# Decoder layer with delta-rule attention, selective scan and mixture of experts

A Trainium2 kernel in raw Bass, and a series of changes to it. Each change is traced through the code, then its result is given.

At build time `Plan.play` list-schedules every operation into one list per engine, and each engine block then walks its own `order[...]` list and calls the matching function. PSUM is shared as eight banks whose uses are numbered in `turns`: a writer waits on `s_free`, and a reader waits on `s_full`. The state-space part runs 32 steps: SP broadcasts a row pair into the ring `bc`, ACT supplies `dA`, a product fills a slot of the ring `hst`, the DVE scans it in place and scales it, and PE sums the states into PSUM through an identity matmul. Four batches of attention alternate between two buffer sets indexed by `x = b % 2`. Expert weights are split by ACT and Pool into a high and a low part, stored to `scr_w` and fetched again into `w_ring`; explicit semaphores order all of this across engines and DMAs.

## The inputs

The reference program's inputs, by name, type and shape:

~~~text
x: float32 [4, 256, 256]
ctx_1024: float32 [4, 256, 128]
L0_attn_Wq: float32 [256, 256]
L0_attn_Wk: float32 [256, 256]
L0_attn_Wv: float32 [256, 256]
L0_attn_Wb: float32 [256, 16]
L0_attn_o_norm_weight: float32 [16]
L0_attn_Wo: float32 [256, 256]
L0_xattn_in_proj_w: float32 [256, 128]
L0_xattn_conv_w: float32 [256, 4]
L0_xattn_conv_b: float32 [256]
L0_xattn_x_proj_w: float32 [40, 256]
L0_xattn_dt_proj_w: float32 [256, 8]
L0_xattn_dt_proj_b: float32 [256]
L0_xattn_A_log: float32 [256, 16]
L0_xattn_D: float32 [256]
L0_ffn_shared_w1: float32 [2, 256, 176]
L0_ffn_shared_b1: float32 [2, 176]
L0_ffn_shared_w2: float32 [2, 176, 256]
L0_ffn_shared_b2: float32 [2, 256]
L0_ffn_routed_w1: float32 [16, 256, 176]
L0_ffn_routed_b1: float32 [16, 176]
L0_ffn_routed_w2: float32 [16, 176, 256]
L0_ffn_routed_b2: float32 [16, 256]
L0_ffn_centroids: float32 [16, 256]
L0_ffn_bias: float32 [16]
~~~

## The kernel

This version passes the check below. Parts that the changes do not touch are left out, as marked.

~~~python
from contextlib import ExitStack
import concourse.bass as bass
from concourse import mybir
F32 = mybir.dt.float32
BF16 = mybir.dt.bfloat16
F32R = mybir.dt.float32r
ALU = mybir.AluOpType
ACT = mybir.ActivationFunctionType
AX_X = mybir.AxisListType.X
P = 128
B, L, D = 4, 256, 256
T = B * L
KT = D // P
H, DH = 16, 16
HH = P // DH
C = 16
NC = L // C
W3 = 3 * C
CH = NC // 2
CLO = 2
BL = 2 * L
GB = 2
GT_ = GB * L
NG = B // GB
DM, DS, DC, DR = 128, 16, 4, 8
DI = 2 * DM
LP = L + DC - 1
NE, NSH, KR, DFF = 16, 2, 4, 176
NX = NE + NSH
FT = -(-NX * DFF // P)
FP = FT * P
EPS = 1e-5
LN2 = 0.6931471805599453
SCALE_LOG2 = 20
LN_EXP = "natural_log_exp_and_others"
HT = 2
TP = HT * DH
NT = P // TP
C_ID, C_BLK, C_E, C_MA, C_MP, C_BIAS = 0, 128, 256, 272, 288, 304
C_HM = C_BIAS + 6
C_HN = C_HM + HT
C_HE = C_HN + HT
BI_ONE, BI_EPS, BI_K, BI_Q, BI_TINY, BI_LESS = range(6)
C_ALL = C_HE + HT * C
TILE_K, TILE_KT, TILE_T, TILE_W = range(4)
TILE_U, TILE_S, TILE_G = TILE_K, TILE_KT, TILE_T
NREC = NC - 2
NITER = NG * DS
MID = 2
GATE_PARTS = 8
NT2 = NG * FT
HC = C // 2
PAD = C * C + C
NWS = 2
FREE = NSH * DFF // P
NHC = 4
RING = 8
HOP = 0.15
NBC = 5
BLOCK, FETCH = 256, 3.75
BEGIN = {1: ("act", "kn"), 2: ("pe", "UW1"), 3: ("dve", "solve2"), "dt": ("dve", "P3"), "scan": ("dve", "qn")}
AHEAD = {("attention", 0): -10, ("attention", 1): -10, ("attention", 3): 230, ("experts", 0): 40, ("experts", 1): -160, ("middle", 0): 240, ("middle", 1): 50, ("ssm", 0): 10}
SSM = ("decay0", "decay1", "dbu", "scan", "add", "padd", "sum", "bc")
MIDDLE = ("gate", "yT", "ynorm", "x3T", "split", *(f"gates{part}" for part in range(GATE_PARTS)))
EXPERTS = ("hid", "relu", "mul", "lo", "out", "wload")
OTHER = ("xe", "conv", "silu", "wb", "b", "beta_st", "dt_rows", "dtlo", "rows", "zero", "dt", "wraw", "whi", "wlo", "wst", "y_out", "sel",
         "b2", "fin", "nst", "nap", "outs")
def stage(name, i):
    if name in SSM:
        return "ssm", i // DS
    if name in MIDDLE:
        return "middle", i
    if name in EXPERTS:
        return "experts", i // FT
    return ("else", 0) if name in OTHER else ("attention", i)
class Plan:
    def __init__(self):
        self.ops, self.turns, self.ins = {}, {}, {}
        self.order = {e: [] for e in ("pe", "act", "dve", "pool", "sp")}
    def op(self, engine, name, which, us, after=(), takes=(), frees=(), lag=0.0, ins=0):
        key = (engine, name, which)
        self.ops[key] = (us, lag, [a for a in after if a], list(takes), list(frees))
        self.ins[key] = ins
        return key
    def play(self, fixed, begin):
        users, way = {k: [] for k in self.ops}, {}
# ... lines 87 to 106 left out
        def choice(k):
            at = max([done[a] + HOP * (a[0] != k[0]) for a in self.ops[k][2]] + [engine[k[0]]])
            banks = []
            for key in self.ops[k][3]:
                name = key[0]
                if name in fixed:
                    b = fixed[name](key)
                    at = max(at, bank_at[b])
                else:
                    free = [b for b in sorted(ring) if b not in banks]
                    b = min(free, key=lambda b: bank_at[b])
                    at = max(at, bank_at[b])
                banks.append(b)
            return at, banks
        while open_:
            ways = {k: choice(k) for k in open_}
            k = min(open_, key=lambda k: (ways[k][0], -way[k] - AHEAD.get(stage(*k[1:]), 0)))
            at, banks = ways[k]
            us, lag, _, takes, frees = self.ops[k]
            open_.remove(k)
            self.order[k[0]].append(k[1:])
            now, left_ins = at + (us if not self.ins[k] else 0.0), self.ins[k]
            while left_ins:
                n = min(left_ins, BLOCK - in_block)
                now += us * n / self.ins[k]
                in_block += n
# ... lines 133 to 142 left out
            for key in frees:
                if key[0] == "bank":
                    ring.add(key[1])
                    bank_at[key[1]] = done[k]
                else:
                    bank_at[self.turns[key][0]] = done[k]
            for n in users[k]:
                left[n] -= 1
                if not left[n]:
                    open_.append(n)
        self.done = done
def attention(op, b, on, wo):
    if b in BEGIN:
        on = [*on, (*BEGIN[b], b - 1)]
    k = op("pe", "k", b, 1.9, on, takes=[("k", b)], ins=16)
    vt = op("dve", "vt", b, .8, [("act", "v", b), *([("pe", "UW1", b - 2)] if b >= 2 else [])])
    beta = op("sp", "beta", b, 2.0, [("sp", "beta_st", 0), *([("dve", "solve2", b - 2)] if b >= 2 else [])], lag=3.0)
    k = op("act", "k", b, .7, [k])
    ssk = op("pe", "ssk", b, 1.2, [k], takes=[("ssk", b)], ins=8)
    r = op("act", "kn", b, 1.5, [ssk, *wo], frees=[("ssk", b)])
    kn = op("dve", "kn", b, .8, [r], frees=[("k", b)])
    q = op("pe", "q", b, 1.9, [ssk], takes=[("q", b)], ins=16)
    q = op("act", "q", b, .7, [q, r])
    ssq = op("pe", "ssq", b, 1.2, [q], takes=[("ssq", b)], ins=8)
    qn = op("act", "qn", b, 1.5, [ssq, kn], frees=[("ssq", b)])
    qn = op("dve", "qn", b, .8, [qn], frees=[("q", b)])
    tile_k = op("act", "tile_k", b, 1.4, [kn])
    p, d, a = tile_k, qn, None
    for w in range(4):
        p = op("pe", f"P{w}", b, 1.5, [p, qn], takes=[(f"P{w}", b)], ins=128)
        d = op("dve", f"P{w}", b, .65, [p, d, beta])
        a = op("act", f"P{w}", b, .95, [d, a], frees=[(f"P{w}", b)])
    s = op("dve", "solve0", b, 7.5, [d])
    s = op("dve", "solve1", b, 6.4, [s])
    s = op("dve", "solve2", b, 1.9, [s, beta])
    tile_t = op("act", "tile_t", b, 1.4, [s])
    uw, w_, u_, gq, h_ = [], [], [], [], []
    for c in range(2):
        uw.append(op("pe", f"UW{c}", b, 1.9, [tile_t, a, vt, *uw], takes=[(f"UW{c}", b)], ins=256))
    for c in range(2):
        w_.append(op("dve", f"UW{c}", b, .9, [uw[c], *w_]))
        u_.append(op("act", f"UW{c}", b, .45, [w_[c], *u_], frees=[(f"UW{c}", b)]))
        p = op("pe", f"GQ{c}", b, 1.5, [w_[c], *gq], takes=[(f"GQ{c}", b)], ins=256)
        gq.append(op("dve", f"GQ{c}", b, 1.4, [p], frees=[(f"GQ{c}", b)]))
        h_.append(op("pe", f"H{c}", b, 1.4, [u_[c], *h_], takes=[(f"H{c}", b)], ins=256 if c == 0 else 224))
    tile_u = op("act", "tile_u", b, 1.4, [u_[1]])
    s = op("act", "H0", b, .25, [h_[0]])
    tile_s, base, o = [], [], []
    for c in range(1, NREC + 1):
        p = op("pe", f"S{c}", b, .4, [s, gq[c // CH], h_[c // CH]], ins=32)
        s = op("act", f"S{c}", b, .25, [p], frees=[(f"H{c // CH}", b)] * (c in (CH - 1, NREC)))
        if c in (CH - 1, NREC):
            tile_s.append(op("act", f"tile_s{c // CH}", b, .85, [s, h_[c // CH]]))
    for c in range(4):
        base.append(op("pe", f"base{c}", b, 1.05, [tile_u, *base], takes=[("O", b)] * (c == 0), ins=128))
    for c in range(2):
        o.append(op("pe", f"O{c}", b, 1.6, [base[3], tile_s[c], gq[1], *o], ins=224 + 32 * c))
    o = op("act", "O1", b, 1.25, [o[1]], frees=[("O", b)])
    ms = op("pe", "ms", b, 1.2, [o], takes=[("ms", b)])
    ms = op("act", "ms", b, 1.4, [ms], frees=[("ms", b)])
    on = op("dve", "on", b, .9, [ms])
    wo = op("pe", "wo", b, 2.0, [on], takes=[("wo", b)], ins=16)
    ln = op("dve", "ln", b, 2.1, [wo], frees=[("wo", b)])
    ln = op("act", "ln", b, .6, [ln])
    return on, wo, op("dve", "lnorm", b, 1.0, [ln])
def work():
# ... lines 209 to 225 left out
    beta = op("act", "b", 0, 3.8, [p, *v, silu[1]], frees=[("b", 0), ("b", 1)])
    op("sp", "beta_st", 0, .6, [beta], lag=2.6)
    dt = op("pe", "dt_rows", 0, 6.7, silu, takes=[("xdbl", 0), ("xdbl", 1)])
    dtlo = op("act", "dtlo", 0, 1.8, [dt, beta])
    rows = op("dve", "rows", 0, 1.4, [dtlo], frees=[("xdbl", 0), ("xdbl", 1)])
    kept = op("sp", "rows", 0, .3, [rows], lag=2.6)
    zero = op("dve", "zero", 0, .5, [rows])
    pe_, act_, dve_ = dtlo, dtlo, rows
    for et in range(2):
        pe_ = op("pe", "dt", et, 2.0, [pe_, (*BEGIN["dt"], 0)], takes=[("dt", et, 0), ("dt", et, 1)])
        act_ = op("act", "dt", et, 7.3, [pe_, dve_] if et else [pe_], frees=[("dt", et, 0), ("dt", et, 1)])
        dve_ = op("pool", "dt", et, 10.4, [act_, kept])
    staged = []
    for g in range(FT):
        r = op("sp", "wraw", g, .3, [staged[g - NWS][1] if g >= NWS else None, ("dve", "dbu", g)], lag=3.5)
        h = op("act", "whi", g, .62, [r])
        lo = op("pool", "wlo", g, 1.3, [h])
        staged.append((lo, op("sp", "wst", g, .3, [lo], lag=4.0)))
    on, wo, lnorm = {}, {}, {}
    for b in range(B):
        on[b], wo[b], lnorm[b] = attention(op, b, [on[b - 2]] if b >= 2 else [eye], [wo[b - 2]] if b >= 2 else [])
    decay, add, scan, dbu, sums, y_out = None, {}, {}, {}, {}, []
    for i in range(NITER):
        th, n = divmod(i, DS)
        bc = op("sp", "bc", i, .3, [kept, dbu.get(i - NBC), add.get(i - NBC)], lag=4.5)
        decay = op("act", "decay0", i, .75, [dve_, zero, scan.get(i - 2), decay])
        decay = op("act", "decay1", i, .75, [decay])
        dbu[i] = op("dve", "dbu", i, 1.1, [bc, dve_, sums.get(i - NHC)])
        scan[i] = op("dve", "scan", i, 2.35, [decay, dbu[i], (*BEGIN["scan"], 0) if i == 0 else None])
        add[i] = op("dve", "add", i, 1.1, [scan[i], bc])
        sums[i] = op("pe", "sum", i, 2.05, [add[i], sums.get(i - 1), *(y_out if n == 0 else [])],
                     takes=[("ysum", th, 0), ("ysum", th, 1)] * (n == 0), ins=8)
        if n == DS - 1:
            y_out = [op("dve", "y_out", th, 1.7, [sums[i], dve_],
                        frees=[("bank", 2), ("bank", 3)] if th == NG - 1 else [("ysum", th, 0), ("ysum", th, 1)])]
            y_done = y_out[0]
            if th == 0:
                y_first = y_done
    chain_end = [on[2], on[3]]
    sel = op("sp", "sel", 0, 1.0, [*chain_end, *[s[1] for s in staged[-NWS:]]], lag=4.0)
    outs, rel, lo_, hid, loads = {}, {}, {}, {}, {}
    normed, seq, out_seq = None, None, None
    mid_done = {}
    for th in range(NG):
        a = op("act", "gate", th, 3.9, [y_first if th == 0 else y_done, lnorm[2 * th], lnorm[2 * th + 1]])
        d = op("dve", "gate", th, 1.7, [a])
        p = op("pe", "yT", th, 2.0, [d], takes=[("yT", th, 0), ("yT", th, 1)])
        d = op("dve", "yT", th, 3.8, [p, normed], frees=[("yT", th, 0), ("yT", th, 1)])
        a = op("act", "yT", th, .6, [d])
        normed = d = op("dve", "ynorm", th, 2.0, [a])
# ... lines 276 to 308 left out
PLAN = work()
def decoder_layer(nc, x_tok_d, x_t_d, ctx_t_d, wqkvb_d, onorm_d, wo_d, inproj_d, convw_d, convb_d, xproj_d,
# ... lines 311 to 314 left out
    scr_w = nc.dram_tensor("scr_w", (FT, P, 2, 2 * D), F32).ap()
    scr_x = nc.dram_tensor("scr_x", (2 * DS, T), F32).ap()
    scr_b = nc.dram_tensor("scr_b", (B, HH, BL), F32).ap()
    with ExitStack() as ctx:
        def sb(name, shape, dt=F32):
            return ctx.enter_context(nc.sbuf_tensor(name, shape, dt))
        def sem(name):
            return ctx.enter_context(nc.semaphore(name))
        def sems(name, n=2):
            return [sem(f"{name}{i}") for i in range(n)]
        bank = [ctx.enter_context(nc.psum_tensor(f"bank{i}", [P, 512], F32)) for i in range(8)]
# ... lines 326 to 365 left out
        def sb_of_layer(name, shape, dt=F32):
            return layer.enter_context(nc.sbuf_tensor(name, shape, dt))
# ... lines 368 to 379 left out
        b2 = sb_of_layer("b2", [NX, D])
        def w1_tile(i, part, kt):
            return w_ring[:, i % RING, part, P * kt:P * kt + P]
        def w2_tile(i, part):
            return w_ring[:, i % RING, part, D:2 * D]
        ident = const[:, C_ID:C_ID + P]
# ... lines 386 to 392 left out
        def bias_col(i):
            return const[:, C_BIAS + i:C_BIAS + i + 1]
# ... lines 395 to 404 left out
        def hcn(t):
            return t.rearrange("p (h c n) -> p h c n", h=2, c=NC)
        def hjn(t):
            return t.rearrange("p (h c n) -> p h c n", h=2, c=CH)
        def hcg(x):
            return tiles[x][TILE_K][:, :, :, :, :, :].rearrange("p a h c g n -> p (a h c) g n").rearrange("p (h c) g n -> p h c g n", h=2)
        def csn(t):
            return t.rearrange("p (c q) -> p c q", c=CLO)[:, :, 0:C * C].rearrange("p c (s n) -> p c s n", s=C)
        def flat(t):
            return t[:, :, :, :].rearrange("p h c n -> p (h c n)")
# ... lines 415 to 442 left out
        s_sp = sem("s_sp")
        s_spf = sem("s_spf")
        s_delta = sem("s_delta")
        s_du = sem("s_du")
        s_act = sem("s_act")
        s_dve = sem("s_dve")
        s_dA0 = sem("s_dA0")
        s_dA = sem("s_dA")
        s_scan = sem("s_scan")
        s_hc = sem("s_hc")
        s_summed = sem("s_summed")
        s_yout = sem("s_yout")
        s_rec = sems("s_rec")
        s_sig = sem("s_sig")
        s_bst = sem("s_bst")
        s_pool = sem("s_pool")
        s_eye = sem("s_eye")
        s_beta = sems("s_beta")
        s_binst = sems("s_binst")
        s_v = sem("s_v")
# ... lines 463 to 500 left out
        LD_SSM, LD_C, LD_ATT, LD_SEL = 8 * 16, 3 * 16, 3 * 16, 2 * 16
        def part(name):
            return slice(CH * int(name[-1]), CH * int(name[-1]) + CH)
        @block.sync
        def _(sp):
            def load(dst, src, s):
                sp.dma_start(dst, src).then_inc(s, 16)
# ... lines 508 to 521 left out
            def read(key):
                b_, n = turns[key]
                sp.wait_ge(s_full[b_], n + 1)
            def keep_beta():
                sp.wait_ge(s_sig, NG)
                for th in range(NG):
                    for half in range(2):
                        sp.dma_start(scr_b[GB * th:GB * th + GB, :, L * half:L * half + L].rearrange("b h l -> h b l"),
                                     at_g[th][HH * half:HH * half + HH, :].rearrange("h (b l) -> h b l", b=GB)).then_inc(s_bst, 16)
# ... lines 531 to 542 left out
            def keep_rows():
                sp.wait_ge(s_rows, NG)
                sp.dma_start(scr_x, rows).then_inc(s_xkept, 16)
            def spread_rows(i):
                th, n = divmod(i, DS)
                if i == 0:
                    sp.wait_ge(s_xkept, 16)
                    sp.wait_ge(s_u, 2)
                if i >= NBC:
                    sp.wait_ge(s_hc, i - NBC + 1)
                sp.dma_start(bc[:, i % NBC, :, :],
                             scr_x.rearrange("(k n) t -> n k t", k=2)[n, :, GT_ * th:GT_ * th + GT_].partition_broadcast(P)).then_inc(s_bc[i % NBC], 16)
            def fetch_raw(g):
                if g >= NWS:
                    sp.wait_ge(s_kept[g % NWS], 16 * (g // NWS))
                sp.dma_start(w_hl[g % NWS][:, 1, :].bitcast(F32), w12_d[g]).then_inc(s_raw[g % NWS], 16)
            def keep(g):
                sp.wait_ge(s_wlo, g + 1)
                sp.dma_start(scr_w[g], w_hl[g % NWS][:, :, :].bitcast(F32)).then_inc(s_kept[g % NWS], 16)
            def fetch(i):
                if i == 0:
                    for s in range(NWS):
                        sp.wait_ge(s_kept[s], 16 * ((FT - 1 - s) // NWS + 1))
                if i < RING:
                    read(("O", B - 2))
                    read(("O", B - 1))
                    for x in range(2):
                        sp.wait_ge(s_on[x], 2)
                else:
                    sp.wait_ge(s_hguse, i - RING + 1)
                sp.dma_start(w_ring[:, i % RING, :, :].bitcast(F32), scr_w[i % FT]).then_inc(s_wld[i % RING], 16)
            def fetch_sel():
                for s in range(NWS):
                    sp.wait_ge(s_kept[s], 16 * ((FT - 1 - s) // NWS + 1))
                for x in range(2):
                    sp.wait_ge(s_on[x], 2)
                load(sel[:, :], sel_d, s_ld_sel)
                load(b2[:, :], b2_d, s_ld_sel)
            def give_out(th):
                for n in range(4 * th, 4 * th + 4):
                    sp.wait_ge(s_last, n + 1)
                    sp.dma_start(out_d[P * n:P * (n + 1), :], xres[:, n, :]).then_inc(s_out, 16)
            for name, which in order["sp"]:
# ... lines 586 to 605 left out
        def _(pool):
            pool.memset(xpad[:, :, :, 0:DC - 1], 0.0).then_inc(s_pad, 1)
            pool.dma_start(dskip[:, :], dskip_d).then_inc(s_ld_small, 16)
            pool.dma_start(onorm[:, :], onorm_d).then_inc(s_ld_small, 16)
            pool.dma_start(b1[:, :], b1_d).then_inc(s_ld_small, 16)
            pool.dma_start(cent[:, :, :], cent_d.rearrange("(k p) e -> p k e", p=P)).then_inc(s_ld_small, 16)
            pool.dma_start(ebias[:, :], ebias_d.rearrange("(a e) -> a e", a=1).partition_broadcast(P)).then_inc(s_ld_small, 16)
            chain = [0]
            def link(ins):
                chain[0] += 1
                ins.then_inc(s_pool, 1)
                pool.wait_ge(s_pool, chain[0])
            def softplus(et):
                pool.wait_ge(s_sp, et + 1)
                link(pool.tensor_tensor(sp_w, sp_w, sp_z, ALU.subtract))
                link(pool.tensor_tensor(sp_l, sp_l, sp_w, ALU.subtract))
                link(pool.tensor_tensor(delta[:, et, :], delta[:, et, :], sp_l, ALU.add))
                pool.nop().then_inc(s_spf, 1)
                pool.nop().then_inc(s_delta, 1)
                if et == 0:
                    pool.wait_ge(s_xkept, 16)
                pool.tensor_tensor(du[:, et, :], delta[:, et, :], u[:, et, :], ALU.mult).then_inc(s_du, 1)
            def split_lo(g):
                pool.wait_ge(s_whi, g + 1)
                w = w_hl[g % NWS]
                pool.tensor_tensor(w[:, 1, :], w[:, 1, :].bitcast(F32), w[:, 0, :], ALU.subtract).then_inc(s_wlo, 1)
            def hidden_lo(i):
                pool.wait_ge(s_hghi, i + 1)
                pool.tensor_tensor(hg_lo[i % 2][:, :], hrel[:, i % 2, :], hg_hi[i % 2][:, :], ALU.subtract).then_inc(s_hglo, 1)
            for name, which in order["pool"]:
                if name == "dt":
                    softplus(which)
                elif name == "wlo":
                    split_lo(which)
                elif name == "lo":
                    hidden_lo(which)
        @block.tensor
        def _(pe):
            def fill(key):
                b_, n = turns[key]
                if n:
                    pe.wait_ge(s_free[b_], n)
                return bank[b_]
            def filled(key, mm):
                mm.then_inc(s_full[turns[key][0]], 1)
            def conv_input(i):
                et, th = divmod(i, 2)
                pe.wait_ge(s_ld_ssm, LD_SSM)
                k = ("xe", i)
                filled(k, pe.matmul(fill(k)[:, :], inproj[:, P * et:P * et + P],
                                    ctxT[:, GT_ * th:GT_ * th + GT_], start=True, stop=True))
            def dt_rows():
                pe.wait_ge(s_u, 2)
                for th in range(NG):
# ... lines 660 to 674 left out
            def dt_all(et):
                pe.wait_ge(s_dtlo, NG)
                for th in range(NG):
                    k = ("dt", et, th)
                    filled(k, pe.matmul(fill(k)[:, :], dtproj[96:96 + DR, P * et:P * et + P],
                                        dtlo[96:96 + DR, GT_ * th:GT_ * th + GT_], start=True, stop=True))
            def sum_states(i):
                th, n = divmod(i, DS)
                pe.wait_ge(s_hc, i + 1)
                for et in range(2):
                    k = ("ysum", th, et)
                    o = fill(k) if n == 0 else bank[turns[k][0]]
                    mm = pe.matmul(o[:, :], ident, hst[i % NHC][:, GT_ * et:GT_ * et + GT_], start=(n == 0), stop=(n == DS - 1))
                    if n == DS - 1:
                        filled(k, mm)
                if n < DS - 1:
                    mm.then_inc(s_summed, 1)
            def products(o, at, x, k, half, c, moving, start, stop):
                for t in range(NT):
                    r = slice(TP * t, TP * t + TP)
                    w = hcg(x)[r, half, c, :, :] if k == TILE_K else tiles[x][k][r, c // CH, half, c % CH, :, :]
                    mm = pe.matmul(o[r, at], w.rearrange("p g n -> p (g n)"), moving[r],
                                   start=start, stop=stop, skip_group_check=True)
                return mm
# ... lines 699 to 822 left out
            def x3_columns(th):
                for n in range(2):
# ... lines 825 to 831 left out
                    filled(k, mm)
            def gates(th, part):
                if part == 0:
                    if th == 0:
# ... lines 836 to 870 left out
            def out_bank(th, tt):
                return bank[turns[("out", th, tt // 2)][0]][:, D * (tt % 2):D * (tt % 2) + D]
# ... lines 873 to 887 left out
            def output_bias(th):
                for tt in range(4):
                    mm = pe.matmul(out_bank(th, tt), gT[th][0:NX, P * tt:P * tt + P], b2[:, :], start=False, stop=True,
                                   skip_group_check=True)
                    if tt % 2:
                        filled(("out", th, tt // 2), mm)
# ... lines 894 to 919 left out
        def _(act):
            chain = [0]
            def link(ins):
                chain[0] += 1
                ins.then_inc(s_act, 1)
                act.wait_ge(s_act, chain[0])
            def take(key):
                b_, n = turns[key]
                act.wait_ge(s_full[b_], n + 1)
                return bank[b_]
            def free(key):
                act.nop().then_inc(s_free[turns[key][0]], 1)
            def signal(ins, s, count, key):
                ins.then_inc(s, 1)
                act.wait_ge(s, count)
                free(key)
            def conv_rows(i):
                et, th = divmod(i, 2)
                k = ("xe", i)
                o = take(k)
                link(act.activation(xpad[:, et, GB * th:GB * th + GB, DC - 1:LP],
                                    o[:, :].rearrange("p (b l) -> p b l", b=GB), ACT.Copy))
                free(k)
                act.nop().then_inc(s_xpad, 1)
            def betas():
                for th in range(NG):
                    k = ("b", th)
                    signal(act.activation(at_g[th][0:H, :], take(k)[0:H, :], ACT.Sigmoid), s_sig, th + 1, k)
                nc.scalar.preload_act_table_set(LN_EXP)
            def silu(et):
                act.wait_ge(s_conv, et + 1)
                act.activation(u[:, et, :], u[:, et, :], ACT.Silu).then_inc(s_u, 1)
            def dt_rows():
                link(act.activation(negA[:, :, :], alog[:, :, :], ACT.Exp))
                link(act.activation(negA[:, :, :], negA[:, :, :], ACT.Copy, scale=-1.0))
                for th in range(NG):
                    o = take(("xdbl", th))
                    act.activation(dtlo[96:96 + DR, GT_ * th:GT_ * th + GT_], o[96:96 + DR, :], ACT.Copy).then_inc(s_dtlo, 1)
            def softplus(et):
                if et:
                    act.wait_ge(s_spf, et)
                for th in range(NG):
                    k = ("dt", et, th)
                    o = take(k)
                    c_ = slice(GT_ * th, GT_ * th + GT_)
                    act.activation(delta[:, et, c_], o[:, :], ACT.Relu, bias=dtb[:, et:et + 1])
                    link(act.activation(sp_l[:, c_], o[:, :], ACT.Abs, bias=dtb[:, et:et + 1]))
                    free(k)
                link(act.activation(sp_z, sp_l, ACT.Exp, scale=-1.0))
                link(act.activation(sp_w, sp_z, ACT.Identity, bias=bias_col(BI_ONE)))
                link(act.activation(sp_l, sp_w, ACT.Ln))
                act.activation(sp_w, sp_w, ACT.Identity, bias=bias_col(BI_LESS)).then_inc(s_sp, 1)
            def decays(i, et):
                th, n = divmod(i, DS)
                if i >= 2:
                    act.wait_ge(s_scan, i - 1)
                else:
                    act.wait_ge(s_delta, 2)
# ... lines 978 to 981 left out
            def spread(x, kind, src, done):
                for g in range(HT):
                    act.activation(tiles[x][kind][:, :, :, :, g, :], hcn(src[:, :]).rearrange("p h (a c) n -> p a h c n", a=2), ACT.Copy,
                                   scale=head_mask[:, g:g + 1]).then_inc(done[x], 1)
            def step(name, b):
# ... lines 987 to 995 left out
                if name in ("kn", "qn"):
# ... lines 997 to 1005 left out
                    act.activation(r, r, ACT.Exp, scale=-0.5,
                                   bias=bias_col(BI_Q if name == "qn" else BI_K)).then_inc(s_rs[x], 1)
                if name == "tile_k":
                    act.wait_ge(s_k[x], n + 1)
# ... lines 1010 to 1068 left out
            def rstd(g):
                norms[g] += 1
                act.wait_ge(s_var[g], norms[g])
                link(act.activation(ln_r[g][:, :], ln_mv[g][:, :, 1], ACT.Ln, bias=bias_col(BI_EPS)))
                act.activation(ln_r[g][:, :], ln_r[g][:, :], ACT.Exp, scale=-0.5).then_inc(s_rstd[g], 1)
            def gate(th):
                act.wait_ge(s_yout, 2 * (th + 1))
                for bb in range(GB):
                    b = GB * th + bb
                    act.wait_ge(s_x2[b], 2)
                    act.activation(delta[:, :, L * b:L * b + L], xres[:, 2 * b:2 * b + 2, :], ACT.Silu).then_inc(s_z, 1)
                nc.scalar.preload_act_table_set(LN_EXP)
            def x3_columns(th):
                for n in range(2):
                    k = ("x3T", th, n)
                    o = take(k)[:, :].rearrange("p (k t) -> p k t", k=KT)
                    at = GT_ * th + L * n
                    signal(act.activation(xT[:, :, at:at + L], o, ACT.Copy),
                           s_x3T, 2 * th + n + 1, k)
            def split_x3(th):
                act.activation(x_hl[th][:, 0, :, :], xT[:, :, GT_ * th:GT_ * th + GT_], ACT.Copy).then_inc(s_xhi, 1)
            def gates(th, part):
                if part == 0:
                    if th == 0:
# ... lines 1093 to 1100 left out
            def split_hi(g):
                act.wait_ge(s_raw[g % NWS], 16 * (g // NWS + 1))
                w = w_hl[g % NWS]
                act.activation(w[:, 0, :], w[:, 1, :].bitcast(F32), ACT.Copy).then_inc(s_whi, 1)
            def hidden_relu(i):
                k = ("h", i)
                o = take(k)
                if i >= 2:
                    act.wait_ge(s_hglo, i - 1)
                signal(act.activation(hrel[:, i % 2, :], o[:, :], ACT.Relu, bias=b1[:, i % FT:i % FT + 1]),
                       s_rel, i + 1, k)
# ... lines 1112 to 1141 left out
        def _(dve):
            chain = [0]
            def link(ins):
                chain[0] += 1
                ins.then_inc(s_dve, 1)
                dve.wait_ge(s_dve, chain[0])
            def take(key):
                b_, n = turns[key]
                dve.wait_ge(s_full[b_], n + 1)
                return bank[b_]
            def free(key):
                dve.nop().then_inc(s_free[turns[key][0]], 1)
            def signal(ins, s, count, key):
                ins.then_inc(s, 1)
                dve.wait_ge(s, count)
                free(key)
# ... lines 1158 to 1172 left out
            def norm_apply(g, first, tiles, done):
                dve.wait_ge(s_rstd[g], norms[g])
                for tt in range(tiles):
                    dve.tensor_scalar(xres[:, first + tt, :], xres[:, first + tt, :], ln_mv[g][:, tt, 0:1],
                                      ln_r[g][:, tt:tt + 1], ALU.subtract, ALU.mult).then_inc(done, 1)
            def conv(et):
                dve.wait_ge(s_ld_ssm, LD_SSM)
                dve.wait_ge(s_pad, 1)
# ... lines 1181 to 1189 left out
            def constants():
                dve.wait_ge(s_ld_c, LD_C)
                for x in range(2):
                    dve.tensor_copy(qke[x][:, :, :, 2 * C:W3].rearrange("p h c n -> p (h c) n"),
                                    eye16.unsqueeze(1).broadcast_to([P, 2 * NC, C])).then_inc(s_eye, 1)
            def row_copies():
                for th in range(NG):
                    k = ("xdbl", th)
                    o = take(k)
                    dve.wait_ge(s_dtlo, th + 1)
                    signal(dve.tensor_copy(rows[:, GT_ * th:GT_ * th + GT_], o[0:2 * DS, :]), s_rows, th + 1, k)
            def begin():
                for k in range(2):
                    v = dA[:, k, :].rearrange("p (n l) -> p n l", l=L)[:, :, 0:1]
                    dve.memset(v, 0.0).then_inc(s_dA0, 1)
                dve.wait_ge(s_dA0, 2)
            def inputs(i):
                th = i // DS
                if i == 0:
                    dve.wait_ge(s_du, 2)
                dve.wait_ge(s_bc[i % NBC], 16 * (i // NBC + 1))
                if i >= NHC:
                    last, n = divmod(i - NHC, DS)
                    if n < DS - 1:
                        dve.wait_ge(s_summed, i - NHC + 1 - last)
                    else:
                        for et in range(2):
                            take(("ysum", last, et))
                link(dve.tensor_tensor(hst[i % NHC].rearrange("p (e t) -> p e t", e=2), du[:, :, GT_ * th:GT_ * th + GT_],
                                       bc[:, i % NBC, 0, :].unsqueeze(1).broadcast_to([P, 2, GT_]), ALU.mult))
            def scan(i):
                dve.wait_ge(s_dA, 2 * (i + 1))
                h = hst[i % NHC]
                link(dve.tensor_tensor_scan(h, dA[:, i % 2, :], h, 0.0, ALU.mult, ALU.add))
                dve.nop().then_inc(s_scan, 1)
            def add_states(i):
                h = hst[i % NHC].rearrange("p (e t) -> p e t", e=2)
                link(dve.tensor_tensor(h, h, bc[:, i % NBC, 1, :].unsqueeze(1).broadcast_to([P, 2, GT_]), ALU.mult))
                dve.nop().then_inc(s_hc, 1)
            def y_out(th):
                if th == 0:
                    dve.wait_ge(s_ld_small, 80)
                c_ = slice(GT_ * th, GT_ * th + GT_)
                for et in range(2):
                    k = ("ysum", th, et)
                    o = take(k)
                    signal(dve.scalar_tensor_tensor(out=u[:, et, c_], in0=u[:, et, c_], scalar=dskip[:, et:et + 1],
                                                    in1=o[:, :], op0=ALU.mult, op1=ALU.add), s_yout, 2 * th + et + 1, k)
            def solve(b, stage):
                x, n = b % 2, b // 2
                a_c, t_c = csn(a_own[x][:, :]), csn(tt_s[x][:, :])
                two = [tmp_o[x][:, :].rearrange("p (s t r) -> p s t r", s=HC, t=HC), sq[x][:, :].rearrange("p (s t r) -> p s t r", s=HC, t=HC)]
                def block(t, i, j):
                    return t[:, :, HC * i:HC * i + HC, HC * j:HC * j + HC]
# ... lines 1244 to 1258 left out
                if stage == 1:
                    y = block(a_c, 1, 0)
                    for left, right, to, sign in ((block(a_c, 0, 1), block(t_c, 1, 1), y, False),
                                                  (block(t_c, 0, 0), y, block(t_c, 0, 1), True)):
                        for c in range(CLO):
                            dve.tensor_tensor(two[c], left[:, c, :, :].unsqueeze(2).broadcast_to([P, HC, HC, HC]),
                                              right[:, c, :, :].rearrange("p r t -> p t r").unsqueeze(1).broadcast_to([P, HC, HC, HC]),
                                              ALU.mult).then_inc(s_dve, 1)
                        for c in range(CLO):
                            chain[0] += 1
# ... lines 1269 to 1273 left out
                if stage == 2:
                    dve.wait_ge(s_binst[x], 16 * (HH // 2) * (n + 1))
                    bt = binst[x][:, :].rearrange("p (c j) -> p j c", c=CLO).unsqueeze(3).broadcast_to([P, C, CLO, C])
                    t_j = t_c.rearrange("p c j t -> p j c t")
                    link(dve.tensor_tensor(t_j, t_j, bt, ALU.mult))
                    dve.transpose(at_g[x][:, :].rearrange("p (h c t) -> p t h c", h=2, c=NC),
                                  t_c.rearrange("p g j t -> p t g j")).then_inc(s_turned[x], 1)
            def step(name, b):
                x, n = b % 2, b // 2
                k = (name, b)
                if name == "vt":
                    dve.wait_ge(s_v, v_order.index(b) + 1)
                    if n:
                        take(("UW1", b - 2))
                    dve.transpose(vkp[x][:, :, :, 0:C].rearrange("p h c n -> p c h n"),
                                  v_w[b][:, :].rearrange("p (c h n) -> p c h n", c=NC, h=2)).then_inc(s_vc[x], 1)
                if name in ("kn", "qn"):
                    is_q = name == "qn"
                    k = (name[0], b)
                    o = take(k)
                    dve.wait_ge(s_rs[x], 2 * n + 1 + is_q)
                    if is_q and n == 0:
                        dve.wait_ge(s_eye, 2)
# ... lines 1297 to 1301 left out
                if name[0] == "P":
# ... lines 1303 to 1305 left out
                    dve.tensor_tensor(vkp[x][:, half, cs, 2 * C:W3], o[:, :, 0:C],
                                      mask_p.unsqueeze(1).broadcast_to([P, CH, C]), ALU.mult).then_inc(s_dve, 1)
                    chain[0] += 1
                    dve.wait_ge(s_beta[x], 16 * HH * (n + 1))
                    dve.tensor_tensor(hcn(at_g[x][:, :])[:, half, cs, :], o[:, :, C:2 * C],
                                      hcn(beta_kc[x][:, :])[:, half, cs, :], ALU.mult).then_inc(s_at[x], 1)
                if name[:5] == "solve":
                    solve(b, int(name[5]))
                if name[:2] == "UW":
                    o = take(k)[:, :].rearrange("p (m n) -> p m n", m=NC)[:, :, C:2 * C]
                    dve.tensor_tensor(tiles[x][TILE_W][:, int(name[2]), :, :, :, :].rearrange("p h c g n -> p (h c) g n"),
                                      o.unsqueeze(2).broadcast_to([P, NC, HT, C]),
                                      head_mask.unsqueeze(1).unsqueeze(3).broadcast_to([P, NC, HT, C]), ALU.mult).then_inc(s_tile_w[x], 1)
                if name[:2] == "GQ":
                    o = hjn(take(k)[:, :])
                    for g in range(HT):
                        dve.scalar_tensor_tensor(out=tiles[x][TILE_G][:, int(name[2]), :, :, g, :].rearrange("p h c n -> p (h c) n"),
                                                 in0=o[:, :, :, 0:C].rearrange("p h c n -> p (h c) n"), scalar=head_minus[:, g:g + 1],
                                                 in1=head_eye[:, g:g + 1, :].broadcast_to([P, NC, C]),
                                                 op0=ALU.mult, op1=ALU.add).then_inc(s_gq[x], 1)
                    q = qke[x][:, :, part(name), 0:C]
                    signal(dve.tensor_tensor(q, q, o[:, :, :, C:2 * C], ALU.subtract),
                           s_gq[x], (HT + 1) * (2 * n + int(name[2]) + 1), k)
                if name == "on":
# ... lines 1330 to 1335 left out
                    dve.scalar_tensor_tensor(out=v, in0=v, scalar=onorm[:, 0:1], in1=k_uv[x][:, :],
                                             op0=ALU.mult, op1=ALU.mult).then_inc(s_on[x], 1)
                if name == "ln":
                    k = ("wo", b)
# ... lines 1340 to 1343 left out
                if name == "lnorm":
                    norm_apply(x, 2 * b, 2, s_x2[b])
            def gate(th):
                dve.wait_ge(s_yout, 2 * (th + 1))
                for bb in range(GB):
                    b = GB * th + bb
                    dve.wait_ge(s_x2[b], 2)
                    dve.wait_ge(s_z, b + 1)
                    yv = u[:, :, L * b:L * b + L]
                    dve.tensor_tensor(yv, yv, delta[:, :, L * b:L * b + L], ALU.mult).then_inc(s_ys, 1)
            def y_rows(th):
                for n in range(2):
                    k = ("yT", th, n)
                    x = xres[:, 4 * th + 2 * n:4 * th + 2 * n + 2, :]
                    link(dve.tensor_tensor(x, x, take(k)[:, :].rearrange("p (t d) -> p t d", t=2), ALU.add))
                    free(k)
                norm_stats(MID, 4 * th, 4)
            def split_x3(th):
                dve.wait_ge(s_xhi, th + 1)
                dve.tensor_tensor(x_hl[th][:, 1, :, :], xT[:, :, GT_ * th:GT_ * th + GT_], x_hl[th][:, 0, :, :],
                                  ALU.subtract).then_inc(s_xlo, 1)
            def gates(th, part):
                rk0, rk1 = rk
                ge = rk0.rearrange("p (t e j) -> p t e j", t=4, e=NE)
# ... lines 1368 to 1423 left out
            def add_experts(th):
                for tt in range(4):
                    k = ("out", th, tt // 2)
                    o = take(k)[:, D * (tt % 2):D * (tt % 2) + D]
                    link(dve.scalar_tensor_tensor(out=xres[:, 4 * th + tt, :], in0=xres[:, 4 * th + tt, :], scalar=2.0,
                                                  in1=o, op0=ALU.mult, op1=ALU.add))
                    if tt % 2:
                        free(k)
            for name, which in order["dve"]:
                if name == "conv":
                    conv(which)
                elif name == "wb":
                    constants()
                elif name == "rows":
                    row_copies()
                elif name == "zero":
                    begin()
                elif name == "dbu":
                    inputs(which)
                elif name == "scan":
                    scan(which)
                elif name == "add":
                    add_states(which)
                elif name == "y_out":
                    y_out(which)
                elif name == "gate":
                    gate(which)
                elif name == "yT":
                    y_rows(which)
# ... lines 1453 to 1468 left out
_OUTS = [((4, 256, 256), "float32")]
def kernel(**inputs):
# ... lines 1471 to 1479 left out
    def side_by_side(shared, routed):
        return np.concatenate([shared, routed], axis=0)
# ... lines 1482 to 1511 left out
    lmask = np.tile((np.arange(NE)[None, :] < np.arange(NE)[:, None]).reshape(1, -1), (P, 1)).astype(np.float32)
    sel = (np.arange(96)[:, None] % 32 == np.arange(FP)[None, :] // DFF).astype(ml_dtypes.bfloat16)
    arrays = {
# ... lines 1515 to 1518 left out
        "onorm": np.tile(v["L0_attn_o_norm_weight"], HH).reshape(P, 1),
# ... lines 1520 to 1539 left out
    args = [nc.dram_tensor(k, a.shape, mybir.dt.from_np(a.dtype), kind="ExternalInput").ap() for k, a in arrays.items()]
    out = nc.dram_tensor("out_0", (T, D), F32, kind="ExternalOutput").ap()
# ... lines 1542 to 1545 left out
~~~

## The check

Each version is built for the chip and then run in the instruction-level simulator with its race detector on. The run must end, and the outputs must be finite and agree with the reference within bounds. A version can fail by a data race (a PSUM bank conflict among them), a semaphore race, a deadlock, NaN or inf, wrong values, a read of memory that it has not written, or a refusal by the build. The simulator fills memory that was never written with NaN and refuses most reads of bytes that still belong to an earlier tile.

## Change 1, to the kernel above

This one passes the check and is taken as given; a later change starts from it.

~~~diff
--- before.py
+++ after.py
@@ -572,8 +572,6 @@
                     sp.wait_ge(s_hguse, i - RING + 1)
                 sp.dma_start(w_ring[:, i % RING, :, :].bitcast(F32), scr_w[i % FT]).then_inc(s_wld[i % RING], 16)
             def fetch_sel():
-                for s in range(NWS):
-                    sp.wait_ge(s_kept[s], 16 * ((FT - 1 - s) // NWS + 1))
                 for x in range(2):
                     sp.wait_ge(s_on[x], 2)
                 load(sel[:, :], sel_d, s_ld_sel)
~~~

## Change 2, on top of change 1

This one passes the check and is taken as given; a later change starts from it.

~~~diff
--- before.py
+++ after.py
@@ -120,7 +120,7 @@
             return at, banks
         while open_:
             ways = {k: choice(k) for k in open_}
-            k = min(open_, key=lambda k: (ways[k][0], -way[k] - AHEAD.get(stage(*k[1:]), 0)))
+            k = min(open_, key=lambda k: (ways[k][0], -way[k]))
             at, banks = ways[k]
             us, lag, _, takes, frees = self.ops[k]
             open_.remove(k)
@@ -152,8 +152,8 @@
                     open_.append(n)
         self.done = done
 def attention(op, b, on, wo):
-    if b in BEGIN:
-        on = [*on, (*BEGIN[b], b - 1)]
+    if b % 2:
+        on = [*on, ("act", "tile_u", b - 1)]
     k = op("pe", "k", b, 1.9, on, takes=[("k", b)], ins=16)
     vt = op("dve", "vt", b, .8, [("act", "v", b), *([("pe", "UW1", b - 2)] if b >= 2 else [])])
     beta = op("sp", "beta", b, 2.0, [("sp", "beta_st", 0), *([("dve", "solve2", b - 2)] if b >= 2 else [])], lag=3.0)
@@ -232,7 +232,7 @@
     zero = op("dve", "zero", 0, .5, [rows])
     pe_, act_, dve_ = dtlo, dtlo, rows
     for et in range(2):
-        pe_ = op("pe", "dt", et, 2.0, [pe_, (*BEGIN["dt"], 0)], takes=[("dt", et, 0), ("dt", et, 1)])
+        pe_ = op("pe", "dt", et, 2.0, [pe_, ("act", "tile_k", 0)], takes=[("dt", et, 0), ("dt", et, 1)])
         act_ = op("act", "dt", et, 7.3, [pe_, dve_] if et else [pe_], frees=[("dt", et, 0), ("dt", et, 1)])
         dve_ = op("pool", "dt", et, 10.4, [act_, kept])
     staged = []
@@ -244,14 +244,14 @@
     on, wo, lnorm = {}, {}, {}
     for b in range(B):
         on[b], wo[b], lnorm[b] = attention(op, b, [on[b - 2]] if b >= 2 else [eye], [wo[b - 2]] if b >= 2 else [])
-    decay, add, scan, dbu, sums, y_out = None, {}, {}, {}, {}, []
+    add, scan, dbu, sums, y_out = {}, {}, {}, {}, []
     for i in range(NITER):
         th, n = divmod(i, DS)
         bc = op("sp", "bc", i, .3, [kept, dbu.get(i - NBC), add.get(i - NBC)], lag=4.5)
-        decay = op("act", "decay0", i, .75, [dve_, zero, scan.get(i - 2), decay])
+        decay = op("act", "decay0", i, .75, [dve_, zero, scan.get(i - 2)])
         decay = op("act", "decay1", i, .75, [decay])
         dbu[i] = op("dve", "dbu", i, 1.1, [bc, dve_, sums.get(i - NHC)])
-        scan[i] = op("dve", "scan", i, 2.35, [decay, dbu[i], (*BEGIN["scan"], 0) if i == 0 else None])
+        scan[i] = op("dve", "scan", i, 2.35, [decay, dbu[i]])
         add[i] = op("dve", "add", i, 1.1, [scan[i], bc])
         sums[i] = op("pe", "sum", i, 2.05, [add[i], sums.get(i - 1), *(y_out if n == 0 else [])],
                      takes=[("ysum", th, 0), ("ysum", th, 1)] * (n == 0), ins=8)
@@ -262,7 +262,7 @@
             if th == 0:
                 y_first = y_done
     chain_end = [on[2], on[3]]
-    sel = op("sp", "sel", 0, 1.0, [*chain_end, *[s[1] for s in staged[-NWS:]]], lag=4.0)
+    sel = op("sp", "sel", 0, 1.0, chain_end, lag=4.0)
     outs, rel, lo_, hid, loads = {}, {}, {}, {}, {}
     normed, seq, out_seq = None, None, None
     mid_done = {}
@@ -1281,8 +1281,6 @@
                 k = (name, b)
                 if name == "vt":
                     dve.wait_ge(s_v, v_order.index(b) + 1)
-                    if n:
-                        take(("UW1", b - 2))
                     dve.transpose(vkp[x][:, :, :, 0:C].rearrange("p h c n -> p c h n"),
                                   v_w[b][:, :].rearrange("p (c h n) -> p c h n", c=NC, h=2)).then_inc(s_vc[x], 1)
                 if name in ("kn", "qn"):
~~~

## Change 3, to the kernel above

This one passes the check and is taken as given; some later changes start from it.

~~~diff
--- before.py
+++ after.py
@@ -449,7 +449,9 @@
         s_dA0 = sem("s_dA0")
         s_dA = sem("s_dA")
         s_scan = sem("s_scan")
+        s_dbu = sem("s_dbu")
         s_hc = sem("s_hc")
+        s_hcp = sem("s_hcp")
         s_summed = sem("s_summed")
         s_yout = sem("s_yout")
         s_rec = sems("s_rec")
~~~

## Change 4, on top of change 2

~~~diff
--- before.py
+++ after.py
@@ -58,21 +58,6 @@
 HOP = 0.15
 NBC = 5
 BLOCK, FETCH = 256, 3.75
-BEGIN = {1: ("act", "kn"), 2: ("pe", "UW1"), 3: ("dve", "solve2"), "dt": ("dve", "P3"), "scan": ("dve", "qn")}
-AHEAD = {("attention", 0): -10, ("attention", 1): -10, ("attention", 3): 230, ("experts", 0): 40, ("experts", 1): -160, ("middle", 0): 240, ("middle", 1): 50, ("ssm", 0): 10}
-SSM = ("decay0", "decay1", "dbu", "scan", "add", "padd", "sum", "bc")
-MIDDLE = ("gate", "yT", "ynorm", "x3T", "split", *(f"gates{part}" for part in range(GATE_PARTS)))
-EXPERTS = ("hid", "relu", "mul", "lo", "out", "wload")
-OTHER = ("xe", "conv", "silu", "wb", "b", "beta_st", "dt_rows", "dtlo", "rows", "zero", "dt", "wraw", "whi", "wlo", "wst", "y_out", "sel",
-         "b2", "fin", "nst", "nap", "outs")
-def stage(name, i):
-    if name in SSM:
-        return "ssm", i // DS
-    if name in MIDDLE:
-        return "middle", i
-    if name in EXPERTS:
-        return "experts", i // FT
-    return ("else", 0) if name in OTHER else ("attention", i)
 class Plan:
     def __init__(self):
         self.ops, self.turns, self.ins = {}, {}, {}
@@ -1281,6 +1266,8 @@
                 k = (name, b)
                 if name == "vt":
                     dve.wait_ge(s_v, v_order.index(b) + 1)
+                    if n:
+                        take(("UW1", b - 2))
                     dve.transpose(vkp[x][:, :, :, 0:C].rearrange("p h c n -> p c h n"),
                                   v_w[b][:, :].rearrange("p (c h n) -> p c h n", c=NC, h=2)).then_inc(s_vc[x], 1)
                 if name in ("kn", "qn"):
~~~

The change deletes BEGIN, AHEAD, the name tuples and stage, and makes vt wait for UW1 of b - 2 before its transpose. Two things are to be checked: whether the s_full count taken for ("UW1", b - 2) is reached without any work behind vt in order["dve"], and whether no remaining line refers to a deleted name.

`if n:` holds for b = 2 and 3 only, so two waits are new. Each asks `s_full` of the bank of `("UW1", b - 2)` for its turn plus one, the same count that the DVE's own `UW` step already takes with `take(k)`. In the plan, `vt` lists `("pe", "UW1", b - 2)` for `b >= 2`, and `play` opens an operation only when `left[n]` has reached 0. PE's UW1 of b - 2, whatever stands ahead of it in `order["pe"]`, and the operations those list as predecessors were therefore all placed before `vt` of b. `vt` of b itself feeds UW of b, not of b - 2. The count is reached from work ahead of `vt`, and no circle forms.

`BEGIN` has five keys. Keys 1, 2 and 3 served `attention`, which now tests `if b % 2:`; the "dt" edge is now `("act", "tile_k", 0)`; the scan's list is `[decay, dbu[i]]`. `AHEAD` and `stage` served the `min` key, now `(ways[k][0], -way[k])`. The four tuples are read inside `stage`, which goes with them.

Verdict: it passes the check.

Result: the version passed the check.

## Change 5, on top of change 3

~~~diff
--- before.py
+++ after.py
@@ -53,13 +53,13 @@
 PAD = C * C + C
 NWS = 2
 FREE = NSH * DFF // P
-NHC = 4
+NHC = 5
 RING = 8
 HOP = 0.15
-NBC = 5
+NBC = 4
 BLOCK, FETCH = 256, 3.75
-BEGIN = {1: ("act", "kn"), 2: ("pe", "UW1"), 3: ("dve", "solve2"), "dt": ("dve", "P3"), "scan": ("dve", "qn")}
-AHEAD = {("attention", 0): -10, ("attention", 1): -10, ("attention", 3): 230, ("experts", 0): 40, ("experts", 1): -160, ("middle", 0): 240, ("middle", 1): 50, ("ssm", 0): 10}
+BEGIN = {2: ("dve", "UW1"), 3: ("dve", "solve0"), "dt": ("dve", "P3"), "scan": ("act", "kn")}
+AHEAD = {("attention", 3): -10, ("experts", 0): 50, ("experts", 1): -70, ("middle", 1): 60, ("ssm", 0): 30, ("ssm", 1): -140, ("else", 0): 190}
 SSM = ("decay0", "decay1", "dbu", "scan", "add", "padd", "sum", "bc")
 MIDDLE = ("gate", "yT", "ynorm", "x3T", "split", *(f"gates{part}" for part in range(GATE_PARTS)))
 EXPERTS = ("hid", "relu", "mul", "lo", "out", "wload")
@@ -237,7 +237,7 @@
         dve_ = op("pool", "dt", et, 10.4, [act_, kept])
     staged = []
     for g in range(FT):
-        r = op("sp", "wraw", g, .3, [staged[g - NWS][1] if g >= NWS else None, ("dve", "dbu", g)], lag=3.5)
+        r = op("sp", "wraw", g, .3, [staged[g - NWS][1] if g >= NWS else None, ("pool", "dbu", g)], lag=3.5)
         h = op("act", "whi", g, .62, [r])
         lo = op("pool", "wlo", g, 1.3, [h])
         staged.append((lo, op("sp", "wst", g, .3, [lo], lag=4.0)))
@@ -245,15 +245,17 @@
     for b in range(B):
         on[b], wo[b], lnorm[b] = attention(op, b, [on[b - 2]] if b >= 2 else [eye], [wo[b - 2]] if b >= 2 else [])
     decay, add, scan, dbu, sums, y_out = None, {}, {}, {}, {}, []
+    padd = {}
     for i in range(NITER):
         th, n = divmod(i, DS)
-        bc = op("sp", "bc", i, .3, [kept, dbu.get(i - NBC), add.get(i - NBC)], lag=4.5)
+        bc = op("sp", "bc", i, .3, [kept, dbu.get(i - NBC), add.get(i - NBC), padd.get(i - NBC)], lag=4.5)
         decay = op("act", "decay0", i, .75, [dve_, zero, scan.get(i - 2), decay])
         decay = op("act", "decay1", i, .75, [decay])
-        dbu[i] = op("dve", "dbu", i, 1.1, [bc, dve_, sums.get(i - NHC)])
-        scan[i] = op("dve", "scan", i, 2.35, [decay, dbu[i], (*BEGIN["scan"], 0) if i == 0 else None])
-        add[i] = op("dve", "add", i, 1.1, [scan[i], bc])
-        sums[i] = op("pe", "sum", i, 2.05, [add[i], sums.get(i - 1), *(y_out if n == 0 else [])],
+        dbu[i] = op("pool", "dbu", i, 2.5, [bc, dve_, sums.get(i - NHC)])
+        scan[i] = op("dve", "scan", i, 2.4, [decay, dbu[i], (*BEGIN["scan"], 0) if i == 0 else None])
+        add[i] = op("dve", "add", i, .7, [scan[i], bc])
+        padd[i] = op("pool", "padd", i, 1.3, [scan[i], bc])
+        sums[i] = op("pe", "sum", i, 2.05, [add[i], padd[i], sums.get(i - 1), *(y_out if n == 0 else [])],
                      takes=[("ysum", th, 0), ("ysum", th, 1)] * (n == 0), ins=8)
         if n == DS - 1:
             y_out = [op("dve", "y_out", th, 1.7, [sums[i], dve_],
@@ -551,7 +553,9 @@
                     sp.wait_ge(s_xkept, 16)
                     sp.wait_ge(s_u, 2)
                 if i >= NBC:
+                    sp.wait_ge(s_dbu, i - NBC + 1)
                     sp.wait_ge(s_hc, i - NBC + 1)
+                    sp.wait_ge(s_hcp, i - NBC + 1)
                 sp.dma_start(bc[:, i % NBC, :, :],
                              scr_x.rearrange("(k n) t -> n k t", k=2)[n, :, GT_ * th:GT_ * th + GT_].partition_broadcast(P)).then_inc(s_bc[i % NBC], 16)
             def fetch_raw(g):
@@ -631,6 +635,26 @@
                 pool.wait_ge(s_whi, g + 1)
                 w = w_hl[g % NWS]
                 pool.tensor_tensor(w[:, 1, :], w[:, 1, :].bitcast(F32), w[:, 0, :], ALU.subtract).then_inc(s_wlo, 1)
+            def inputs(i):
+                th = i // DS
+                if i == 0:
+                    pool.wait_ge(s_du, 2)
+                pool.wait_ge(s_bc[i % NBC], 16 * (i // NBC + 1))
+                if i >= NHC:
+                    last, n = divmod(i - NHC, DS)
+                    if n < DS - 1:
+                        pool.wait_ge(s_summed, i - NHC + 1 - last)
+                    else:
+                        for et in range(2):
+                            b_, turn = turns[("ysum", last, et)]
+                            pool.wait_ge(s_full[b_], turn + 1)
+                pool.tensor_tensor(hst[i % NHC].rearrange("p (e t) -> p e t", e=2), du[:, :, GT_ * th:GT_ * th + GT_],
+                                   bc[:, i % NBC, 0, :].unsqueeze(1).broadcast_to([P, 2, GT_]), ALU.mult).then_inc(s_dbu, 1)
+            def add_states(i):
+                pool.wait_ge(s_bc[i % NBC], 16 * (i // NBC + 1))
+                pool.wait_ge(s_scan, i + 1)
+                h = hst[i % NHC][:, GT_:2 * GT_]
+                pool.tensor_tensor(h, h, bc[:, i % NBC, 1, :], ALU.mult).then_inc(s_hcp, 1)
             def hidden_lo(i):
                 pool.wait_ge(s_hghi, i + 1)
                 pool.tensor_tensor(hg_lo[i % 2][:, :], hrel[:, i % 2, :], hg_hi[i % 2][:, :], ALU.subtract).then_inc(s_hglo, 1)
@@ -639,6 +663,10 @@
                     softplus(which)
                 elif name == "wlo":
                     split_lo(which)
+                elif name == "dbu":
+                    inputs(which)
+                elif name == "padd":
+                    add_states(which)
                 elif name == "lo":
                     hidden_lo(which)
         @block.tensor
@@ -683,6 +711,7 @@
             def sum_states(i):
                 th, n = divmod(i, DS)
                 pe.wait_ge(s_hc, i + 1)
+                pe.wait_ge(s_hcp, i + 1)
                 for et in range(2):
                     k = ("ysum", th, et)
                     o = fill(k) if n == 0 else bank[turns[k][0]]
~~~

The change plans dbu and a new padd on the Pool engine with handlers and waits there, resizes NHC and NBC, and retunes BEGIN and AHEAD. Two things are to be checked: whether the DVE's scan starts only after Pool's inputs has written hst[i % NHC], and whether the two add_states functions together multiply each half of hst by its bc row exactly once.

Planned on "pool", the 32 `dbu` entries leave `order["dve"]`, so the DVE's own `inputs` is no longer called. Pool's `inputs(0)` waits for `s_du` at 2 and `s_bc[0]` at 16, writes all 1024 columns of `hst[0]` and raises `s_dbu`. The diff waits for `s_dbu` in `spread_rows`, from i = NBC = 4. The DVE's `scan(0)` still waits for `dve.wait_ge(s_dA, 2 * (i + 1))`, then reads and rewrites those same columns. The decays behind `s_dA` start at `s_delta` 2, raised ahead of the second `du` product.

The plan's edge from `dbu[i]` to `scan[i]` shapes the lists, while engines synchronize only through semaphores, as the Trainium skill states under "Trainium Architecture — The Big Picture". Pool and DVE thus both write `hst[0]` with nothing between them.

The DVE's `add_states` still multiplies `[P, 2, GT_]`, both halves, and Pool's multiplies `GT_:2 * GT_` again, so the second half is scaled twice by unordered writers. That fault comes later, since both follow `scan(0)`. The first collision is the unordered pair of writes to `hst[0]`.

Verdict: it fails with a data race.

Result: the version failed with a data race.

~~~text
RaceCondition: Single-core race (core 0)
WRITE(arena_h) without proper synchronization with prior op WRITE(arena_h) which is DVE instruction #96, but this WRITE is only synchronized with DVE instructions through #59.
Prior Instruction I-7346 : DVE TensorScalarPtr wait:S[s_dA]>=2 out=[dt.float32@arena_h_set:[[5120, 128], [1, 1024]]] in=[dt.float32@arena_s_set:[[2072, 128], [1, 1024]], 0, dt.float32@arena_h_set:[[5120, 128], [1, 1024]]] op0=AluOpType.mult reverse0=False op1=AluOpType.add reverse1=False apply_transpose=False is_tensor_scalar_addr=False is_scalar_tensor_tensor=True is_tensor_tensor_scan=True negate_second_output=False  update:S[s_dve]++1
[cut]
~~~

## Change 6, on top of change 3

~~~diff
--- before.py
+++ after.py
@@ -237,7 +237,7 @@
         dve_ = op("pool", "dt", et, 10.4, [act_, kept])
     staged = []
     for g in range(FT):
-        r = op("sp", "wraw", g, .3, [staged[g - NWS][1] if g >= NWS else None, ("dve", "dbu", g)], lag=3.5)
+        r = op("sp", "wraw", g, .3, [staged[g - NWS][1] if g >= NWS else None, ("pool", "dbu", g)], lag=3.5)
         h = op("act", "whi", g, .62, [r])
         lo = op("pool", "wlo", g, 1.3, [h])
         staged.append((lo, op("sp", "wst", g, .3, [lo], lag=4.0)))
@@ -245,15 +245,17 @@
     for b in range(B):
         on[b], wo[b], lnorm[b] = attention(op, b, [on[b - 2]] if b >= 2 else [eye], [wo[b - 2]] if b >= 2 else [])
     decay, add, scan, dbu, sums, y_out = None, {}, {}, {}, {}, []
+    padd = {}
     for i in range(NITER):
         th, n = divmod(i, DS)
-        bc = op("sp", "bc", i, .3, [kept, dbu.get(i - NBC), add.get(i - NBC)], lag=4.5)
+        bc = op("sp", "bc", i, .3, [kept, dbu.get(i - NBC), add.get(i - NBC), padd.get(i - NBC)], lag=4.5)
         decay = op("act", "decay0", i, .75, [dve_, zero, scan.get(i - 2), decay])
         decay = op("act", "decay1", i, .75, [decay])
-        dbu[i] = op("dve", "dbu", i, 1.1, [bc, dve_, sums.get(i - NHC)])
-        scan[i] = op("dve", "scan", i, 2.35, [decay, dbu[i], (*BEGIN["scan"], 0) if i == 0 else None])
-        add[i] = op("dve", "add", i, 1.1, [scan[i], bc])
-        sums[i] = op("pe", "sum", i, 2.05, [add[i], sums.get(i - 1), *(y_out if n == 0 else [])],
+        dbu[i] = op("pool", "dbu", i, 2.5, [bc, dve_, sums.get(i - NHC)])
+        scan[i] = op("dve", "scan", i, 2.4, [decay, dbu[i], (*BEGIN["scan"], 0) if i == 0 else None])
+        add[i] = op("dve", "add", i, .7, [scan[i], bc])
+        padd[i] = op("pool", "padd", i, 1.3, [scan[i], bc])
+        sums[i] = op("pe", "sum", i, 2.05, [add[i], padd[i], sums.get(i - 1), *(y_out if n == 0 else [])],
                      takes=[("ysum", th, 0), ("ysum", th, 1)] * (n == 0), ins=8)
         if n == DS - 1:
             y_out = [op("dve", "y_out", th, 1.7, [sums[i], dve_],
@@ -551,7 +553,9 @@
                     sp.wait_ge(s_xkept, 16)
                     sp.wait_ge(s_u, 2)
                 if i >= NBC:
+                    sp.wait_ge(s_dbu, i - NBC + 1)
                     sp.wait_ge(s_hc, i - NBC + 1)
+                    sp.wait_ge(s_hcp, i - NBC + 1)
                 sp.dma_start(bc[:, i % NBC, :, :],
                              scr_x.rearrange("(k n) t -> n k t", k=2)[n, :, GT_ * th:GT_ * th + GT_].partition_broadcast(P)).then_inc(s_bc[i % NBC], 16)
             def fetch_raw(g):
@@ -631,6 +635,26 @@
                 pool.wait_ge(s_whi, g + 1)
                 w = w_hl[g % NWS]
                 pool.tensor_tensor(w[:, 1, :], w[:, 1, :].bitcast(F32), w[:, 0, :], ALU.subtract).then_inc(s_wlo, 1)
+            def inputs(i):
+                th = i // DS
+                if i == 0:
+                    pool.wait_ge(s_du, 2)
+                pool.wait_ge(s_bc[i % NBC], 16 * (i // NBC + 1))
+                if i >= NHC:
+                    last, n = divmod(i - NHC, DS)
+                    if n < DS - 1:
+                        pool.wait_ge(s_summed, i - NHC + 1 - last)
+                    else:
+                        for et in range(2):
+                            b_, turn = turns[("ysum", last, et)]
+                            pool.wait_ge(s_full[b_], turn + 1)
+                pool.tensor_tensor(hst[i % NHC].rearrange("p (e t) -> p e t", e=2), du[:, :, GT_ * th:GT_ * th + GT_],
+                                   bc[:, i % NBC, 0, :].unsqueeze(1).broadcast_to([P, 2, GT_]), ALU.mult).then_inc(s_dbu, 1)
+            def add_states(i):
+                pool.wait_ge(s_bc[i % NBC], 16 * (i // NBC + 1))
+                pool.wait_ge(s_scan, i + 1)
+                h = hst[i % NHC][:, GT_:2 * GT_]
+                pool.tensor_tensor(h, h, bc[:, i % NBC, 1, :], ALU.mult).then_inc(s_hcp, 1)
             def hidden_lo(i):
                 pool.wait_ge(s_hghi, i + 1)
                 pool.tensor_tensor(hg_lo[i % 2][:, :], hrel[:, i % 2, :], hg_hi[i % 2][:, :], ALU.subtract).then_inc(s_hglo, 1)
@@ -639,6 +663,10 @@
                     softplus(which)
                 elif name == "wlo":
                     split_lo(which)
+                elif name == "dbu":
+                    inputs(which)
+                elif name == "padd":
+                    add_states(which)
                 elif name == "lo":
                     hidden_lo(which)
         @block.tensor
@@ -683,6 +711,7 @@
             def sum_states(i):
                 th, n = divmod(i, DS)
                 pe.wait_ge(s_hc, i + 1)
+                pe.wait_ge(s_hcp, i + 1)
                 for et in range(2):
                     k = ("ysum", th, et)
                     o = fill(k) if n == 0 else bank[turns[k][0]]
@@ -1205,28 +1234,15 @@
                     v = dA[:, k, :].rearrange("p (n l) -> p n l", l=L)[:, :, 0:1]
                     dve.memset(v, 0.0).then_inc(s_dA0, 1)
                 dve.wait_ge(s_dA0, 2)
-            def inputs(i):
-                th = i // DS
-                if i == 0:
-                    dve.wait_ge(s_du, 2)
-                dve.wait_ge(s_bc[i % NBC], 16 * (i // NBC + 1))
-                if i >= NHC:
-                    last, n = divmod(i - NHC, DS)
-                    if n < DS - 1:
-                        dve.wait_ge(s_summed, i - NHC + 1 - last)
-                    else:
-                        for et in range(2):
-                            take(("ysum", last, et))
-                link(dve.tensor_tensor(hst[i % NHC].rearrange("p (e t) -> p e t", e=2), du[:, :, GT_ * th:GT_ * th + GT_],
-                                       bc[:, i % NBC, 0, :].unsqueeze(1).broadcast_to([P, 2, GT_]), ALU.mult))
             def scan(i):
                 dve.wait_ge(s_dA, 2 * (i + 1))
-                h = hst[i % NHC]
-                link(dve.tensor_tensor_scan(h, dA[:, i % 2, :], h, 0.0, ALU.mult, ALU.add))
+                dve.wait_ge(s_dbu, i + 1)
+                link(dve.tensor_tensor_scan(hst[i % NHC], dA[:, i % 2, :], hst[i % NHC], 0.0, ALU.mult, ALU.add))
                 dve.nop().then_inc(s_scan, 1)
             def add_states(i):
-                h = hst[i % NHC].rearrange("p (e t) -> p e t", e=2)
-                link(dve.tensor_tensor(h, h, bc[:, i % NBC, 1, :].unsqueeze(1).broadcast_to([P, 2, GT_]), ALU.mult))
+                dve.wait_ge(s_bc[i % NBC], 16 * (i // NBC + 1))
+                h = hst[i % NHC][:, 0:GT_]
+                link(dve.tensor_tensor(h, h, bc[:, i % NBC, 1, :], ALU.mult))
                 dve.nop().then_inc(s_hc, 1)
             def y_out(th):
                 if th == 0:
@@ -1440,8 +1456,6 @@
                     row_copies()
                 elif name == "zero":
                     begin()
-                elif name == "dbu":
-                    inputs(which)
                 elif name == "scan":
                     scan(which)
                 elif name == "add":
~~~

The change moves inputs to the Pool engine and splits add_states between Pool and DVE, using s_dbu and s_hcp. Two things are to be checked: whether every writer and reader of hst[i % NHC] across Pool, DVE and PE is ordered by s_dbu, s_scan, s_hc, s_hcp and s_summed, and whether spread_rows refills bc[:, i % NBC] only after all three of its readers.

For step i, Pool's `inputs` writes `hst[i % NHC]` and raises `s_dbu`; `scan` waits for it at i + 1. The `s_scan` nop stands behind `link`, which waits for the scan to complete. Pool then scales columns 512 to 1023 and raises `s_hcp`; the DVE, behind its linked scan, scales 0 to 511 and links before `s_hc`. PE waits for both counts before its two matmuls. At i = 4 `inputs` reuses slot 0 and asks `s_summed` for 1; where step i - 4 has n = 15, it asks both `ysum` banks' `s_full`. The `s_summed` increment sits on the second matmul, and matmuls complete in program order, as the Trainium skill states under "TensorE: Matmul & The Clock Gate". The chain closes over all users of a slot.

`bc` has five slots. `inputs` reads row 0, the two `add_states` read row 1, and `spread_rows` asks `s_dbu`, `s_hc` and `s_hcp` each for i - NBC + 1. The plan carries the matching edges `dbu.get`, `add.get` and `padd.get`, and `("pool", "dbu", g)` exists for all 25 values of g. All three reads precede the refill.

Verdict: it passes the check.

Result: the version passed the check.
